# A change to a kernel

A Trainium2 kernel in raw Bass. Each change is traced through the code before it is run; then its result is given, and at the end why.

## The kernel

This version passes the check below. Parts that the changes do not touch are left out, as marked.

~~~python
import math
from contextlib import ExitStack
import concourse.bass as bass
from concourse import mybir
F32, BF16, FP16 = mybir.dt.float32, mybir.dt.bfloat16, mybir.dt.float16
I32, I16, F8 = mybir.dt.int32, mybir.dt.int16, mybir.dt.float8e4
BYTES = {F32: 4, BF16: 2, FP16: 2, I32: 4, I16: 2, F8: 1}
ALU = mybir.AluOpType
ACT = mybir.ActivationFunctionType
AX = mybir.AxisListType.X
ROP = bass.bass_isa.ReduceOp
ds = bass.ds
P = 128
N = 4096
NT = N // P
CH = 512
NC = N // CH
HEADS = 3
RB = 1024
NRB = N // RB
HB = 4
CW = 1024
NW = N // CW
TS = 4
AS = 4
# ... lines 26 to 31 stand in the diff
SHIFT = 713.0 / 64.0
PART = KL * HEADS
POISON = float(2.0 ** 60)
CLEAN = float(2.0 ** 40)
LN2 = math.log(2.0)
LN2_HI = 355.0 / 512.0
LN2_LO = LN2 - LN2_HI
ROUND = float(1.5 * 2 ** 23)
# ... lines 40 to 46 left out
C_ID, C_OFF, C_ONE, C_SD, C_SC, C_KK, C_PR, C_SG, C_AV, C_ST, C_END = (
# ... lines 48 to 50 left out
def build(nc, a, out):
    with ExitStack() as ctx:
# ... lines 53 to 56 left out
        def sb(name, shape, dt, kb=None):
            size = BYTES[dt] * math.prod(shape[1:])
            if kb is None:
                off = small[0]
                small[0] = (off + size + 63) // 64 * 64
                assert small[0] <= R
            else:
                off = R + int(kb * KB)
            return nc.alloc_sbuf_tensor_at(name, shape, dt, offset=off)
# ... lines 66 to 69 left out
        class Chain:
            def __init__(self, eng, s, start=0):
                self.eng, self.s, self.start, self.n = eng, s, start, 0
            def link(self, ins):
                ins.then_inc(self.s, 1)
                self.n += 1
                self.eng.wait_ge(self.s, self.start + self.n)
# ... lines 77 to 79 left out
        selD, selCf = cst[:, C_SD:C_SD + 6], cst[:, C_SC:C_SC + 6]
# ... lines 81 to 84 left out
        selC = sb("selC", [P, 6], BF16)
        dpt = sb("dpt", [P, 2 * NT * HEADS], F32)
        wm = sb("wm", [P, 2 * NT * HEADS], F32)
        lev = sb("lev", [P, KL], F32)
# ... lines 89 to 91 left out
        zero = sb("zero", [P, CH], BF16)
        xT = sb("xT", [P, N], F32, 0)
        hT = sb("hT", [P, N], F32, 16)
# ... lines 95 to 97 left out
        sqT = [sb(f"sqT{i}", [P, CH], F32, kb) for i, kb in enumerate((48, 50, 120, 122))]
# ... lines 99 to 105 left out
        uvx = sb("uvx", [P, NT, 3, 6], BF16, 193.25)
        negs = sb("negs", [P, NT], F32, 194.5)
        Pb = sb("Pb", [P, N], BF16, 144)
        zs = sb("zs", [P, NT, 18], F32, 144)
        z6 = sb("z6", [P, NT, 6], F32, 147)
# ... lines 111 to 135 stand in the diff
        Tt = [sb(f"Tt{i}", [P, HEADS + 1, 2, P], BF16, 48 + 2 * i) for i in range(AS)]
        ss = [sb(f"ss{i}", [P, HEADS, RB], BF16, 64 + 6 * i) for i in range(2)]
        ph = [sb(f"ph{i}", [P, HEADS, RB], BF16, 76 + 6 * i) for i in range(2)]
        pl = [sb(f"pl{i}", [P, HEADS, RB], BF16, 88 + 6 * i) for i in range(2)]
        KR = sb("KR", [P, HEADS, N], I16, 100)
# ... lines 141 to 148 left out
        gR = [sb(f"gR{i}", [P, CH], F32, 40 + 2 * i) for i in range(2)]
        gZ = [sb(f"gZ{i}", [P, CH], F32, 44 + 2 * i) for i in range(2)]
        gM = [sb(f"gM{i}", [P, CH], F32, 48 + 2 * i) for i in range(2)]
        gU = [sb(f"gU{i}", [P, CH], F32, 52 + 2 * i) for i in range(2)]
# ... lines 153 to 186 left out
        psum = ctx.enter_context(nc.psum_tensor("psum", [P, NC, CH], F32))
        flat = psum[:, :, :].rearrange("p b c -> p (b c)")
        hT_d = dram("hT_d", [P, N], F32)
# ... lines 190 to 198 left out
        dve_steps, dve_lv, dve_ffn0, dve_gru, dve_ffn1 = S("dve_steps", "dve_lv", "dve_ffn0", "dve_gru", "dve_ffn1")
# ... lines 200 to 207 left out
        range_l, range_g, groups_ok, frac_ok, wm_ok = S(
            "range_l", "range_g", "groups_ok", "frac_ok", "wm_ok")
        lv_cap, lv_exp, lv_w, lv_sum, lv_copied, lv_ind, lv_sel = S(
            "lv_cap", "lv_exp", "lv_w", "lv_sum", "lv_copied", "lv_ind", "lv_sel")
        ly_in, ly_mask, ly_sum, ly_diag, ly_w, ly_cap, ly_exp, lv_all, dve_ly = S(
            "ly_in", "ly_mask", "ly_sum", "ly_diag", "ly_w", "ly_cap", "ly_exp", "lv_all", "dve_ly")
        kr_ok, kr_out, den_out, den_back, rden_ok, rden_out = S(
            "kr_ok", "kr_out", "den_out", "den_back", "rden_ok", "rden_out")
        th_in, th_hi, th_lo = S("th_in", "th_hi", "th_lo")
# ... lines 217 to 241 left out
        def wide(q):
            return ds(q * CW, CW)
        block = ctx.enter_context(nc.Block())
        @block.sync
        def _(sp):
# ... lines 247 to 252 left out
            for n in range(MS, NT):
                if n == NT // 2:
                    sp.wait_ge(ln_done, 2)
                    sp.dma_start(hT_d, hT[:, :]).then_inc(spilled, 16)
# ... lines 257 to 259 left out
                sp.dma_start(diag_d.rearrange("(a b) -> a b", a=16),
                             bass.AP(adj.tensor, 0, [[256 * (N + 1), 16], [N + 1, 256]])).then_inc(x_in, 16)
            sp.wait_ge(nsign_ok, 1)
            nsign = sp.value_load(nsg[0:1, 0:1], min_val=1, max_val=2)
            with sp.If(nsign == 2):
# ... lines 265 to 281 stand in the diff
            sp.wait_ge(den_out, 16)
            sp.dma_start(den96[:, :], den_d.rearrange("i (a b) -> (i a) b", b=P)).then_inc(den_back, 16)
            sp.wait_ge(kr_out, 16)
            sp.dma_start(KR[:, :, :].rearrange("p i n -> p (i n)"),
                         kr_d.rearrange("i n -> (i n)").partition_broadcast(P)).then_inc(kr_out, 16)
            with sp.Fori(0, nsign) as sg:
                with sp.Fori(0, NT // TS) as i:
                    for s in range(TS):
                        sp.wait_ge(t_lo, sg * NT + TS * i + s + TS + 1)
                        sp.dma_start(T_d[ds((sg * NT + TS * i + s) * P, P), :],
                                     tb[s][:, :, :, :].rearrange("p h l f -> p (h l f)")).then_inc(t_out[s], 16)
            for s in range(TS):
                sp.wait_ge(t_out[s], nsign * (16 * NT // TS) + 16)
# ... lines 295 to 300 left out
            with sp.Fori(0, NRB) as rb:
                with sp.Fori(0, nsign) as sg:
                    with sp.Fori(0, NT // AS) as i:
                        for s in range(AS):
                            n = (rb * nsign + sg) * NT + AS * i + s
# ... lines 306 to 309 left out
                            sp.dma_start(Tt[s][:, :, :, :].rearrange("p h l f -> p (h l f)"),
                                         T_d[ds((sg * NT + AS * i + s) * P, P), :]).then_inc(a_in[s], 16)
# ... lines 312 to 320 left out
            def ffn_loads(k, nE, nF):
# ... lines 322 to 334 left out
                def weights(q, e):
                    sp.dma_start(mB[e][:, :], mk_d[k][e, ds(q * CW, CW)].partition_broadcast(P)).then_inc(mB_in[e // 2], 16)
# ... lines 337 to 357 left out
            with sp.Fori(1, NT // 4) as i:
                for s in range(4):
                    sp.wait_ge(l_lo, 4 * i + s - 3)
                    sp.dma_start(A4[s][:, :], adj[ds((4 * i + s) * P, P), :]).then_inc(l_in[s], 16)
# ... lines 362 to 365 left out
            sp.wait_ge(spilled, 16)
        @block.gpsimd
        def _(pool):
            pool.wait_ge(range_l, 1)
# ... lines 370 to 379 stand in the diff
                pool.wait_ge(es_out, HEADS * rb + HEADS + 1)
                for q in range(rb * RB // CH, (rb + 1) * RB // CH):
                    c = slice(q * CH, (q + 1) * CH)
                    pool.tensor_tensor(esT[:, c], esT[:, c], esP[:, 1, c], ALU.add).then_inc(es_add, 1)
                    pool.wait_ge(es_add, q + 1)
                    pool.tensor_tensor(esT[:, c], esT[:, c], esP[:, 2, c], ALU.add).then_inc(es_ok, 1)
            for rb in range(NRB):
                with pool.Fori(0, nsign) as sg:
                    for lo, hi in ((0, rb * TPB), (rb * TPB, rb * TPB + TPB), (rb * TPB + TPB, NT)):
                        if lo == hi:
                            continue
                        with pool.Fori(lo // AS, hi // AS) as i:
                            for s in range(AS):
                                n = (rb * nsign + sg) * NT + AS * i + s
                                pool.wait_ge(a_in[s], ((rb * nsign + sg) * (NT // AS) + i) * 32 + 32)
                                if lo == rb * TPB:
                                    blk = Ab[s][:, ds((AS * i + s - rb * TPB) * P, P)]
# ... lines 397 to 415 left out
            def bilinear_weights():
                pool.wait_ge(b_hi, 1)
                pool.tensor_tensor(bw2[1][:, :], bw2f[:, :], bw2[0][:, :], ALU.subtract).then_inc(b_w_lo, 1)
                pool.wait_ge(b_hi, 2)
                pool.tensor_tensor(bw1b[1][:, :], bw1[:, :], bw1b[0][:, :], ALU.subtract).then_inc(b_w_lo, 1)
# ... lines 421 to 427 left out
            def split_x(n, s):
                hi = Xb[0][:, ds(n, 1), :].rearrange("p o f -> p (o f)")
                pool.wait_ge(b_x_hi, n + 1)
                pool.tensor_tensor(Xb[1][:, ds(n, 1), :].rearrange("p o f -> p (o f)"), xf[s][:, :], hi,
                                   ALU.subtract).then_inc(b_x, 1)
# ... lines 433 to 442 left out
        def ln_scalar(act):
# ... lines 444 to 456 left out
            def turned_back(hf):
                act.wait_ge(ln_back, hf + 1)
                nc.scalar.activation(hT[:, hf * N // 2:(hf + 1) * N // 2], flat[:, hf * N // 2:(hf + 1) * N // 2],
                                     ACT.Copy).then_inc(ln_done, 1)
# ... lines 461 to 473 left out
        def lt_scalar(act, k, between=lambda: None):
            for q in range(NC):
# ... lines 476 to 478 left out
                nc.scalar.activation(sqT[q % 4][:, :], hc[:, q * CH:(q + 1) * CH],
# ... lines 480 to 484 left out
        def _(act):
            ln_scalar(act)
            act.wait_ge(nsign_ok, 1)
            nsign = act.value_load(nsg[0:1, 0:1], min_val=1, max_val=2)
            signed = act.value_load(nsg[0:1, 2:3], min_val=0, max_val=1)
            act.wait_ge(frac_ok, 1)
            nc.scalar.activation(wm[:, :], f6[:, :, :].rearrange("p s t -> p (s t)"), ACT.Exp).then_inc(wm_ok, 1)
# ... lines 492 to 509 stand in the diff
                with act.Fori(0, NT // TS) as i:
                    for s in range(TS):
                        n = sg * NT + TS * i + s
                        act.wait_ge(t_mul, n + TS + 1)
                        act.wait_ge(t_out[s], (sg * (NT // TS) + i) * 16 + 16)
                        nc.scalar.activation(tb[s][:, :, 0, :], tf[s][:, :, :], ACT.Copy).then_inc(t_hi, 1)
            act.sem_inc(a_relu, 1)
            def weigh(rb, m, s):
                t = AU * m + s
                n = rb * nsign * NT + t
# ... lines 520 to 526 stand in the diff
                    nc.scalar.activation(Ab[s % AS][:, :], Ab[s % AS][:, :], ACT.Relu,
                                         scale=sgnT[:, ds(t, 1)]).then_inc(a_relu, 1)
                act.wait_ge(a_relu, signed * (n + 1) + 1)
                act.wait_ge(a_prep, n + 1)
                act.wait_ge(a_mm, n + 1)
                nc.scalar.activation(Ahi[s % AS][:, :], Ab[s % AS][:, :], ACT.Copy).then_inc(a_hi, 1)
            def evacuate(rb):
                act.wait_ge(a_mm, (rb + 1) * nsign * NT + AS)
                nc.scalar.activation(nsT[:, rb * RB:(rb + 1) * RB], flat[:, HEADS * RB:], ACT.Copy).then_inc(ns_out, 1)
                nc.scalar.activation(esP[:, 2, rb * RB:(rb + 1) * RB], flat[:, 2 * RB:HEADS * RB],
                                     ACT.Copy).then_inc(ns_out, 1)
# ... lines 538 to 547 left out
            def gates(n, s):
                act.wait_ge(g_ps, n + 1)
                act.wait_ge(g_new, n + 1)
                nc.scalar.activation(gR[s][:, :], psum[:, 4 * s, :], ACT.Sigmoid,
                                     bias=gbr[:, s, 0:1]).then_inc(g_gate, 1)
                nc.scalar.activation(gZ[s][:, :], psum[:, 4 * s + 1, :], ACT.Sigmoid,
                                     bias=gbr[:, s, 1:2]).then_inc(g_gate, 1)
            def candidate(n, s):
                act.wait_ge(g_nin, n + 3)
                nc.scalar.activation(gM[s][:, :], gM[s][:, :], ACT.Tanh, bias=gruB[:, 2 * s, 2:3]).then_inc(g_tanh, 1)
# ... lines 558 to 565 left out
            def ffn_weights(k, nE, nF):
                act.wait_ge(r_in, 96 * (k + 1))
                for i in range(2):
                    nc.scalar.activation(fW[i][0][:, 0:nE * nF * P], fWs[i][:, 0:nE * nF * P],
                                         ACT.Copy).then_inc(fw_hi, 1)
            def ffn_scalar(k, nE, nF, func):
                for q in range(NC):
                    act.wait_ge(ln_done, 3 + NC * 2 * k + q)
                    nc.scalar.activation(hTp[0][:, q * CH:(q + 1) * CH], hT[:, q * CH:(q + 1) * CH],
                                         ACT.Copy).then_inc(fh_hi, 1)
                act.sem_inc(act_done[k], 2)
                ring, hold = (9, 8)[k], (3, 4)[k]
                def high(q, j):
                    act.wait_ge(act_done[k], q * (nE * nF) + 2 + j + 1)
                    act.wait_ge(down_done[k], q * nE + (j - ring) // nF + hold + 1)
                    nc.scalar.activation(hidp[j % ring][:, 0, :], hid[j % HB][:, :],
                                         ACT.Copy).then_inc(hid_hi[k], 1)
                def hidden(q, j):
                    act.wait_ge(hid_lo[k], q * (nE * nF) + j + 1)
                    act.wait_ge(up_done[k], q * (nE * nF) + j + 1)
                    nc.scalar.activation(hid[j % HB][:, :], flat[:, j % 2 * CW:j % 2 * CW + CW], func,
                                         bias=fB1[:, j:j + 1]).then_inc(act_done[k], 1)
# ... lines 588 to 594 left out
                nc.scalar.activation(rs[:, 3, :], rs[:, 2, :], ACT.Exp).then_inc(r_exp, 1)
                for b in range(4):
                    act.wait_ge(r_tr, 4 * k + b + 1)
                    half = N // 2 + b % 2 * (N // 4)
                    nc.scalar.activation(mk8[:, b * N // 4:(b + 1) * N // 4], flat[0:NE, half:half + N // 4],
                                         ACT.Copy).then_inc(r_mk8, 1)
# ... lines 601 to 612 left out
            nc.scalar.activation(bw2[0][:, :], bw2f[:, :], ACT.Copy).then_inc(b_hi, 1)
            nc.scalar.activation(bw1b[0][:, :], bw1[:, :], ACT.Copy).then_inc(b_hi, 1)
            for q in range(NC):
                act.wait_ge(ln_done, 3 + NC + q)
                nc.scalar.activation(h3b[0][:, q * CH:(q + 1) * CH], hT[:, q * CH:(q + 1) * CH],
                                     ACT.Copy).then_inc(b_hi, 1)
            act.wait_ge(b_node_ok, 1)
            act.sem_inc(b_prod_a, 2)
            def scaled_products(n, s):
                act.wait_ge(b_ps, n + 1)
                act.wait_ge(b_half, n + 1)
                for k in range(K1 // 2):
                    last = nc.scalar.activation(
                        prod[s][:, :, k], psum[:, 4 * s + k // 4, k % 4 * P:k % 4 * P + P], ACT.Copy,
                        scale=nodek[:, ds(n, 1), k:k + 1].rearrange("p o k -> p (o k)"))
                last.then_inc(b_prod_a, 1)
            def high_x(n, s):
                act.wait_ge(b_sum, n + 3)
                nc.scalar.activation(Xb[0][:, ds(n, 1), :].rearrange("p o f -> p (o f)"), xf[s][:, :],
                                     ACT.Copy).then_inc(b_x_hi, 1)
# ... lines 633 to 641 left out
            with act.Fori(0, NT // 4) as i:
                for s in range(4):
                    act.wait_ge(l_in[s], i * 16 + 16)
                    act.wait_ge(l_mm, 4 * i + s + 1)
                    nc.scalar.activation(A4hi[s][:, :], A4[s][:, :], ACT.Copy).then_inc(l_hi, 1)
# ... lines 647 to 658 left out
        def lt_tensor(pe, k):
# ... lines 660 to 667 left out
            for q in range(NC):
                pe.wait_ge(lt_squared, NC * k + q + 1)
                for t in range(4):
                    last = nc.tensor.matmul(psum[:, 0, 4 * q + t:4 * q + t + 1], sqT[q % 4][:, t * P:(t + 1) * P],
                                            mean[:, 0:1], start=(q == 0 and t == 0), stop=True,
                                            skip_group_check=True)
# ... lines 674 to 681 left out
        def _(pe):
# ... lines 683 to 698 left out
            for b in range(2):
                nc.tensor.matmul(psum[:, b, 0:288], zero[:, 0:P], zero[:, 0:288], start=True, stop=False,
                                 skip_group_check=True)
            def sums(mask, uv, done):
                for t in range(NT):
                    last = nc.tensor.matmul(psum[:, t // 16, 18 * (t % 16):18 * (t % 16) + 18],
                                            mask(t * P, P), uv,
                                            start=False, stop=False, skip_group_check=True)
# ... lines 707 to 717 left out
            with pe.If(nsign == 2):
                with pe.Fori(0, NT) as t:
                    pe.wait_ge(x_mask, t + 2)
                    sums(lambda c, w: Pb[:, c:c + w], uvx[:, ds(t, 1), :, :].rearrange("p o a b -> p (o a b)"), x_sum)
            pe.wait_ge(groups_ok, 1)
            groups = pe.value_load(nsg[0:1, 1:2], min_val=1, max_val=1 << 20)
            def levels(mask, w, done):
                for q in range(NC):
                    last = nc.tensor.matmul(psum[:, q, :], w,
                                            mask(q * CH, CH), start=False, stop=False,
# ... lines 728 to 739 stand in the diff
                        pe.wait_ge(ly_mask, g * NT + t + 2)
# ... lines 741 to 756 stand in the diff
                    pe.wait_ge(t_lo, n + 1)
                    pe.wait_ge(t_mul, n + 1)
                    nc.tensor.transpose(psum[:, s, HEADS * P:], hT[:, t * P:(t + 1) * P], ident)
                    for w, (x, y) in enumerate(((0, 0), (0, 1), (1, 0))):
                        last = nc.tensor.matmul(psum[:, s, 0:HEADS * P], hTs[x][:, t * P:(t + 1) * P],
                                                gwb[y][:, :], start=(w == 0), stop=(w == 2))
                    last.then_inc(t_ps, 1)
            pe.sem_inc(a_mm, AS)
            pe.wait_ge(t_lo, nsign * NT + TS)
# ... lines 766 to 872 left out
            for t in range(NT):
# ... lines 874 to 876 left out
                for w, (x, y) in enumerate(((0, 0), (0, 1), (1, 0))):
                    last = nc.tensor.matmul(psum[:, 0, K1 * t:K1 * t + K1], h3b[x][:, t * P:(t + 1) * P],
                                            bw1b[y][:, :], start=(t == 0 and w == 0), stop=True,
                                            skip_group_check=True)
# ... lines 881 to 898 left out
            for q in range(NC):
                nc.tensor.matmul(psum[:, q, :], wb[:, :], hT[:, q * CH:(q + 1) * CH], start=True, stop=False,
                                 skip_group_check=True)
            pe.wait_ge(b_x, NT + 2)
            pe.sem_inc(l_mm, 4)
            with pe.Fori(0, NT // 4) as i:
                for s in range(4):
# ... lines 906 to 908 left out
                    for w, mv in ((0, A4hi), (0, A4lo), (1, A4hi)):
                        for q in range(NC):
                            last = nc.tensor.matmul(psum[:, q, :], Xb[w][:, ds(n, 1), :].rearrange("p o f -> p (o f)"),
                                                    mv[s][:, q * CH:(q + 1) * CH], start=False, stop=False,
                                                    skip_group_check=True)
# ... lines 914 to 917 left out
        def _(dve):
# ... lines 919 to 934 left out
            def ln_vector():
                def centred(hf):
# ... lines 937 to 941 left out
                    V.tensor_tensor(hn[:, t, :], ps, stat[:, 1, t].unsqueeze(2).to_broadcast([P, 16, P]),
                                    ALU.subtract).then_inc(ln_centred, 1)
# ... lines 944 to 967 left out
            def low_weights(k, nE, nF):
                for i in range(2):
                    dve.wait_ge(fw_hi, 2 * k + i + 1)
                    V.tensor_tensor(fW[i][1][:, 0:nE * nF * P], fWs[i][:, 0:nE * nF * P],
                                    fW[i][0][:, 0:nE * nF * P], ALU.subtract).then_inc(f_lo, 1)
            def lt_vector(k, between=lambda: None):
                for q in range(NC):
                    xq = slice(q * CH, (q + 1) * CH)
                    dve.wait_ge(lt_mean, NC * k + q + 1)
                    V.tensor_tensor(hc[:, xq], xT[:, xq], psum[:, q, :], ALU.subtract).then_inc(lt_centred, 1)
# ... lines 978 to 981 left out
                inverse_root(slice(0, NT)).then_inc(ln_normed, 1)
                for q in range(NC):
                    xq = slice(q * CH, (q + 1) * CH)
                    dve.wait_ge(ln_back, 3 + NC * k + q)
                    V.tensor_tensor(hT[:, xq], hc[:, xq], psum[:, q, :], ALU.mult).then_inc(ln_done, 1)
# ... lines 987 to 1023 left out
            with dve.If(nsign == 2):
                with dve.Fori(0, NT) as t:
# ... lines 1026 to 1030 left out
                    V.tensor_scalar(Pb[:, :], Ar[0][:, :], 0.0, None, ALU.is_lt).then_inc(x_mask, 1)
# ... lines 1032 to 1038 left out
            for sg in range(2):
                e3 = e6[:, sg, :].rearrange("p (t h) -> p t h", h=HEADS)
                c.link(V.scalar_tensor_tensor(out=e3, in0=z4[:, :, sg, :], scalar=SLOPE, in1=z4[:, :, sg, :],
# ... lines 1042 to 1045 left out
            c.link(V.tensor_scalar(q6[:, :, :], e6[:, :, :], 1.0 / LN2, None, ALU.mult))
            c.link(V.tensor_scalar(q6[:, :, :], q6[:, :, :], ROUND, None, ALU.add))
            c.link(V.tensor_scalar(q6[:, :, :], q6[:, :, :], -ROUND, None, ALU.add))
            c.link(V.scalar_tensor_tensor(out=f6[:, :, :], in0=q6[:, :, :], scalar=-LN2_HI, in1=e6[:, :, :],
                                          op0=ALU.mult, op1=ALU.add))
            V.scalar_tensor_tensor(out=f6[:, :, :], in0=q6[:, :, :], scalar=-LN2_LO, in1=f6[:, :, :],
                                   op0=ALU.mult, op1=ALU.add).then_inc(frac_ok, 1)
# ... lines 1053 to 1055 left out
            for sg in range(2):
                d3 = dpt[:, sg * NT * HEADS:(sg + 1) * NT * HEADS].rearrange("p (t h) -> p t h", h=HEADS)
                c.link(V.tensor_tensor(d3, q6[:, sg, :].rearrange("p (t h) -> p t h", h=HEADS),
                                       sm[:, 3:6].unsqueeze(1).to_broadcast([P, NT, HEADS]), ALU.subtract))
            c.link(V.tensor_scalar(dpt[:, :], dpt[:, :], 1.0 / LEVEL, None, ALU.mult))
            c.link(V.tensor_reduce(sm[:, 8:9], dpt[:, :], AX, ALU.min))
            V.tensor_scalar(sm[:, 6:7], sm[:, 8:9], -1.0, None, ALU.mult).then_inc(range_l, 1)
            dve.wait_ge(range_g, 2)
# ... lines 1064 to 1100 stand in the diff
                        V.tensor_tensor(blk, blk, offd, ALU.mult).then_inc(ly_diag, 1)
# ... lines 1102 to 1127 stand in the diff
                def scaled(t, s):
                    dve.wait_ge(t_ps, sg * NT + t + 1)
                    dve.wait_ge(t_lo, sg * NT + t + 1)
                    V.scalar_tensor_tensor(
                        out=tf[s][:, :, :], in0=psum[:, s, :].rearrange("p (h f) -> p h f", f=P),
                        scalar=sgn[:, ds(sg, 1)],
                        in1=wm4[:, ds(sg * NT + t, 1), :].rearrange("p o h -> p (o h)").unsqueeze(2)
                        .to_broadcast([P, HEADS + 1, P]),
                        op0=ALU.mult, op1=ALU.mult).then_inc(t_mul, 1)
                def low(t, s):
                    dve.wait_ge(t_hi, sg * NT + t + 1)
                    V.tensor_tensor(tb[s][:, :, 1, :], tf[s][:, :, :], tb[s][:, :, 0, :],
                                    ALU.subtract).then_inc(t_lo, 1)
                scaled(0, 0)
                with dve.Fori(0, NT // TS - 1) as i:
                    for s in range(TS):
                        scaled(TS * i + s + 1, (s + 1) % TS)
                        low(TS * i + s, s)
                for s in range(TS):
                    if s < TS - 1:
                        scaled(NT - TS + s + 1, s + 1)
                    low(NT - TS + s, s)
# ... lines 1150 to 1157 left out
            def weighted_parts(rb, m, s):
# ... lines 1159 to 1161 left out
                V.tensor_tensor(Alo[s % AS][:, :], Ab[s % AS][:, :], Ahi[s % AS][:, :], ALU.subtract).then_inc(a_lo, 1)
                dve.wait_ge(a_s, n + 1)
                dve.wait_ge(a_mm, n + 3)
                V.tensor_tensor(ph[s % 2][:, :, :], ss[s % 2][:, :, :],
                                Ahi[s % AS][:, :].unsqueeze(1).to_broadcast([P, HEADS, RB]), ALU.mult).then_inc(a_ph, 1)
                dve.wait_ge(a_lo, n + AS + 1)
                V.tensor_tensor(pl[s % 2][:, :, :], ss[s % 2][:, :, :],
                                Alo[s % AS][:, :].unsqueeze(1).to_broadcast([P, HEADS, RB]), ALU.mult).then_inc(a_pl, 1)
# ... lines 1170 to 1216 left out
            def ffn_vector(k, nE, nF):
# ... lines 1218 to 1222 left out
                for q in range(NC):
                    c_q = slice(q * CH, (q + 1) * CH)
                    dve.wait_ge(fh_hi, NC * k + q + 1)
                    V.tensor_tensor(hTp[1][:, c_q], hT[:, c_q], hTp[0][:, c_q], ALU.subtract).then_inc(f_lo, 1)
                dve.wait_ge(r_ps, k + 1)
                ps = psum[:, 0, 0:NT * NE].rearrange("p (t e) -> p t e", e=NE)
                V.tensor_tensor(lg[:, :, :], ps, rb2[:, 0, :].unsqueeze(1).to_broadcast(T), ALU.add).then_inc(r_sel, 1)
# ... lines 1230 to 1242 left out
                V.tensor_tensor(rs[:, 2, :], rs[:, 1, :], rs[:, 0, :], ALU.subtract).then_inc(r_sel, 1)
# ... lines 1244 to 1250 left out
                def high(q, e):
# ... lines 1252 to 1255 left out
                    def lo(j):
# ... lines 1257 to 1262 left out
                        V.tensor_tensor(hidp[j % ring][:, 1, :], hid[j % HB][:, :], hidp[j % ring][:, 0, :],
                                        ALU.subtract).then_inc(hid_lo[k], 1)
# ... lines 1265 to 1269 left out
                def weighted(q, e, f):
                    xq, p = xT[:, wide(q)], e - (nE - NE)
                    if p >= 0 and p % 2 == 0:
                        dve.wait_ge(mB_in[p // 2], (k * NW + q + 1) * 32)
                    dve.wait_ge(down_done[k], q * nE + hold + e + 1)
                    y = flat[:, (2 + e % 2) * CW:(3 + e % 2) * CW]
                    if p < 0:
                        f.link(V.scalar_tensor_tensor(out=xq, in0=y, scalar=fB2[:, e:e + 1], in1=xq,
                                                      op0=ALU.add, op1=ALU.add))
                    else:
                        f.link(V.scalar_tensor_tensor(out=yT[e % 2][:, :], in0=y, scalar=fB2[:, e:e + 1],
                                                      in1=mB[p][:, :], op0=ALU.add, op1=ALU.mult))
                        f.link(V.tensor_tensor(xq, xq, yT[e % 2][:, :], ALU.add))
                    dve.sem_inc(y_used[k], 1)
                def chunk(q, more):
                    f = Chain(dve, fsem, q * per)
# ... lines 1286 to 1298 left out
            for q in range(NC):
                c_q = slice(q * CH, (q + 1) * CH)
                dve.wait_ge(b_hi, q + 3)
                V.tensor_tensor(h3b[1][:, c_q], hT[:, c_q], h3b[0][:, c_q], ALU.subtract).then_inc(b_split, 1)
# ... lines 1303 to 1307 left out
            def products(n, s):
                dve.wait_ge(b_ps, n + 1)
                dve.wait_ge(b_half, n + 1)
                V.tensor_tensor(prod[s][:, :, K1 // 2:].rearrange("p f k -> p k f"),
                                psum[:, 4 * s + 2:4 * s + 4, :].rearrange("p b (k f) -> p (b k) f", f=P),
                                nodek[:, ds(n, 1), K1 // 2:].rearrange("p o k -> p (o k)").unsqueeze(2)
                                .to_broadcast([P, K1 // 2, P]), ALU.mult).then_inc(b_prod_d, 1)
# ... lines 1315 to 1328 left out
            with dve.Fori(0, NT // 4) as i:
                for s in range(4):
                    dve.wait_ge(l_hi, 4 * i + s + 1)
                    dve.wait_ge(l_mm, 4 * i + s + 1)
                    V.tensor_tensor(A4lo[s][:, :], A4[s][:, :], A4hi[s][:, :], ALU.subtract).then_inc(l_lo, 1)
# ... lines 1334 to 1341 left out
def kernel(**inputs):
# ... lines 1343 to 1358 left out
    for h in range(HEADS):
        for part in range(2):
            rows = slice(part * PART + h * KL, part * PART + (h + 1) * KL)
# ... lines 1362 to 1406 left out
~~~

## The check

Each version is built for the chip and then run in the instruction-level simulator with its race detector on. The run must end, and the outputs must be finite and agree with the reference within bounds. A version can fail by a data race, a semaphore race, a deadlock, NaN or inf, wrong values, a read of memory that it has not written, or a refusal by the build. The simulator fills memory that was never written with NaN and refuses most reads of bytes that still belong to an earlier tile. The race detector takes semaphore waits and drains, with what follows from them, as order. Queue order serves between TensorE's matmuls and transposes, except in the row-tile case below; on another engine it does not order a compute instruction's write after an earlier compute instruction's read, whatever the distance. It also counts as data races, when nothing orders them, two engines on one PSUM bank and 32-partition quadrant, reads included; two matmuls from different row tiles of one tiling mode into one bank and quadrant; and two Pool instructions in which different Q7 cores both read or both write the same 16 partitions, the cores being counted from each operand's start partition. A wait on an engine's compute instruction covers its earlier compute instructions. Most reads of SBUF or PSUM bytes last written under another tensor's name are refused, padding included.

## Change 1, to the kernel above

~~~diff
--- before.py
+++ after.py
@@ -26,6 +26,7 @@
 AU = 8
 MS = 4
 TPB = RB // P
+QT = 8
 LEVEL = 64
 KL = 21
 STEP = 55.5
@@ -111,25 +112,26 @@
         e6 = sb("e6", [P, 2, NT * HEADS], F32, 148)
         q6 = sb("q6", [P, 2, NT * HEADS], F32, 149)
         f6 = sb("f6", [P, 2, NT * HEADS], F32, 150)
-        lvU = sb("lvU", [P, NT * HEADS, KL], F32, 144)
-        lvE = sb("lvE", [P, NT * HEADS, KL], F32, 152)
-        lvW = sb("lvW", [P, NT * HEADS, KL], F32, 160)
-        lvP = sb("lvP", [P, NT * HEADS, KL], F32, 168)
+        lvU = sb("lvU", [P, QT * HEADS, KL], F32, 144)
+        lvW = sb("lvW", [P, QT * HEADS, KL], F32, 146)
+        lvE = [sb(f"lvE{i}", [P, QT * HEADS, KL], F32, 148 + 2 * i) for i in range(2)]
+        lvP = [sb(f"lvP{i}", [P, QT * HEADS, KL], F32, 152 + 2 * i) for i in range(2)]
+        rem = sb("rem", [P, 2 * NT * HEADS], F32, 144)
         lw = sb("lw", [P, NT, P], BF16, 176)
-        lsum = sb("lsum", [P, N], F32, 144)
-        lind = sb("lind", [P, N], BF16, 160)
+        lsr = [sb(f"lsr{i}", [P, CH], F32, 144 + 2 * i) for i in range(4)]
+        lir = [sb(f"lir{i}", [P, CH], BF16, 152 + i) for i in range(4)]
         acc6 = sb("acc6", [6, N], F32, 184)
         kr16 = sb("kr16", [6, N], I16, 144)
         den96 = sb("den96", [96, P], F32, 152)
-        cls = sb("cls", [P, 2 * NT * HEADS], F32, 164)
-        rem = sb("rem", [P, 2 * NT * HEADS], F32, 165)
-        pow2 = sb("pow2", [P, 2 * NT * HEADS], BF16, 166)
-        gw = sb("gw", [P, HEADS * P], F32, 168)
-        gwb = [sb(f"gwb{i}", [P, HEADS * P], BF16, 169.5 + .75 * i) for i in range(2)]
-        hTs = [sb(f"hTs{i}", [P, N], BF16, 32 + 8 * i) for i in range(2)]
-        wm4 = sb("wm4", [P, 2 * NT, HEADS + 1], F32, 180)
+        pow2 = sb("pow2", [P, 2 * NT * HEADS], BF16, 159)
+        cls = sb("cls", [P, 2 * NT * HEADS], F32, 200)
+        wm4 = sb("wm4", [P, 2 * NT, HEADS + 1], F32, 200.75)
+        hT2 = sb("hT2", [P, N], F32, 128)
+        gw = sb("gw", [P, HEADS * P], F32, 156)
+        gwb = [sb(f"gwb{i}", [P, HEADS * P], BF16, 157.5 + .75 * i) for i in range(2)]
+        hTs = [sb(f"hTs{i}", [P, N], BF16, 160 + 8 * i) for i in range(2)]
         tf = [sb(f"tf{i}", [P, HEADS + 1, P], F32, 124 + 2 * i) for i in range(TS)]
-        tb = [sb(f"tb{i}", [P, HEADS + 1, 2, P], BF16, 172 + 2 * i) for i in range(TS)]
+        tb = [sb(f"tb{i}", [P, HEADS + 1, 2, P], BF16, 132 + 2 * i) for i in range(TS)]
         Ab = [sb(f"Ab{i}", [P, RB], F32, 4 * i) for i in range(AS)]
         Ahi = [sb(f"Ahi{i}", [P, RB], BF16, 32 + 2 * i) for i in range(AS)]
         Alo = [sb(f"Alo{i}", [P, RB], BF16, 40 + 2 * i) for i in range(AS)]
@@ -265,17 +267,20 @@
                 with sp.Fori(0, NT) as t:
                     sp.wait_ge(x_mask, t + 1)
                     sp.dma_start(Ar[0][:, :], adj[ds(t * P, P), :]).then_inc(x_in2, 16)
+            sp.wait_ge(frac_ok, 1)
+            sp.dma_start(hT2[:, :], hT_d).then_inc(th_in, 16)
+            sp.dma_start(gw[:, :], a["gatW"]).then_inc(th_in, 16)
             sp.wait_ge(groups_ok, 1)
             groups = sp.value_load(nsg[0:1, 1:2], min_val=1, max_val=1 << 20)
             with sp.If(nsign == 2):
+                sp.wait_ge(th_lo, 2)
                 with sp.Fori(0, groups) as g:
                     with sp.Fori(0, NT) as t:
-                        sp.wait_ge(ly_w, g + 1)
+                        sp.wait_ge(ly_w, 4 * g + 4)
                         sp.wait_ge(ly_mask, g * NT + t + 1)
                         sp.dma_start(Ar[0][:, :], adj[ds(t * P, P), :]).then_inc(ly_in, 16)
             sp.wait_ge(lv_all, groups)
             sp.dma_start(hT[:, :], hT_d).then_inc(th_in, 16)
-            sp.dma_start(gw[:, :], a["gatW"]).then_inc(th_in, 16)
             sp.wait_ge(kr_ok, 1)
             sp.dma_start(den_d, acc6[3:6, :]).then_inc(den_out, 16)
             sp.dma_start(kr_d, kr16[0:3, :]).then_inc(kr_out, 16)
@@ -370,10 +375,15 @@
             pool.partition_all_reduce(sm[:, 3:6], sm[:, 0:3], P, ROP.max).then_inc(range_g, 1)
             pool.wait_ge(range_l, 2)
             pool.partition_all_reduce(sm[:, 7:8], sm[:, 6:7], P, ROP.max).then_inc(range_g, 1)
+            pool.memset(acc6[:, :], 0.0).then_inc(range_g, 1)
+            pool.wait_ge(th_in, 32)
+            pool.wait_ge(lv_w, NT // QT)
+            pool.tensor_copy(gwb[0][:, :], gw[:, :]).then_inc(th_hi, 1)
             pool.wait_ge(th_hi, 1)
             pool.tensor_tensor(gwb[1][:, :], gw[:, :], gwb[0][:, :], ALU.subtract).then_inc(th_lo, 1)
+            pool.tensor_copy(hTs[0][:, :], hT2[:, :]).then_inc(th_hi, 1)
             pool.wait_ge(th_hi, 2)
-            pool.tensor_tensor(hTs[1][:, :], hT[:, :], hTs[0][:, :], ALU.subtract).then_inc(th_lo, 1)
+            pool.tensor_tensor(hTs[1][:, :], hT2[:, :], hTs[0][:, :], ALU.subtract).then_inc(th_lo, 1)
             pool.wait_ge(nsign_ok, 1)
             nsign = pool.value_load(nsg[0:1, 0:1], min_val=1, max_val=2)
             def head_sums(rb):
@@ -492,18 +502,21 @@
             act.wait_ge(groups_ok, 1)
             groups = act.value_load(nsg[0:1, 1:2], min_val=1, max_val=1 << 20)
             with act.Fori(0, groups) as g:
-                act.wait_ge(lv_cap, g + 1)
-                nc.scalar.activation(lvE[:, :, :], lvE[:, :, :], ACT.Exp, scale=LEVEL * LN2).then_inc(lv_exp, 1)
+                def exponent(sign_cap, sign_exp):
+                    for k in range(NT // QT):
+                        act.wait_ge(sign_cap, 4 * g + k + 1)
+                        nc.scalar.activation(lvE[k % 2][:, :, :], lvE[k % 2][:, :, :], ACT.Exp,
+                                             scale=LEVEL * LN2).then_inc(sign_exp, 1)
+                exponent(lv_cap, lv_exp)
+                act.wait_ge(frac_ok, g + 2)
+                nc.scalar.activation(pow2[:, :], rem[:, :], ACT.Exp, scale=LEVEL * LN2).then_inc(wm_ok, 1)
                 with act.If(nsign == 2):
-                    act.wait_ge(ly_cap, g + 1)
-                    nc.scalar.activation(lvE[:, :, :], lvE[:, :, :], ACT.Exp, scale=LEVEL * LN2).then_inc(ly_exp, 1)
+                    exponent(ly_cap, ly_exp)
                 act.wait_ge(lv_all, g + 1)
-                nc.scalar.activation(lsum[:, 0:N // 2], flat[:, 0:N // 2], ACT.Copy).then_inc(lv_copied, 1)
-            act.wait_ge(frac_ok, 2)
-            nc.scalar.activation(pow2[:, :], rem[:, :], ACT.Exp, scale=LEVEL * LN2).then_inc(wm_ok, 1)
-            act.wait_ge(th_in, 32)
-            nc.scalar.activation(gwb[0][:, :], gw[:, :], ACT.Copy).then_inc(th_hi, 1)
-            nc.scalar.activation(hTs[0][:, :], hT[:, :], ACT.Copy).then_inc(th_hi, 1)
+                for q in range(NC):
+                    if q >= 4:
+                        act.wait_ge(lv_sel, NC * g + q - 3)
+                    nc.scalar.activation(lsr[q % 4][:, :], psum[:, q, :], ACT.Copy).then_inc(lv_copied, 1)
             for s in range(TS):
                 act.sem_inc(t_out[s], 16)
             with act.Fori(0, nsign) as sg:
@@ -520,7 +533,7 @@
                 act.wait_ge(a_pl, n + 1)
                 for h in range(HEADS):
                     last = nc.scalar.activation(ss[s % 2][:, h, :], KR[:, h, rb * RB:(rb + 1) * RB], ACT.Sigmoid,
-                                                scale=STEP, bias=dpt[:, ds(t * HEADS + h, 1)])
+                                                scale=STEP, bias=cls[:, ds(t * HEADS + h, 1)])
                 last.then_inc(a_s, 1)
                 with act.If(nsign == 2):
                     act.wait_ge(a_prep, n + 1)
@@ -728,12 +741,15 @@
                                             skip_group_check=True)
                 last.then_inc(done, 1)
             with pe.Fori(0, groups) as g:
-                pe.wait_ge(lv_w, g + 1)
-                pe.wait_ge(lv_ind, 3 * g + 1)
+                pe.wait_ge(lv_ind, 24 * g + 1)
                 for q in range(NC):
                     nc.tensor.matmul(psum[:, q, :], zero[:, 0:P], zero[:, :], start=True, stop=False,
                                      skip_group_check=True)
                 for t in range(NT):
+                    if t % QT == 0:
+                        pe.wait_ge(lv_w, 4 * g + t // QT + 1)
+                        nc.tensor.matmul(psum[:, 0, 0:1], zero[:, 0:P], zero[:, 0:1], start=False, stop=False,
+                                         skip_group_check=True)
                     levels(lambda c, w: keep[:, t * N + c:t * N + c + w], lw[:, t, :], lv_sum)
                 with pe.If(nsign == 2):
                     with pe.Fori(0, NT) as t:
@@ -741,16 +757,14 @@
                         levels(lambda c, w: Pb[:, c:c + w], lw[:, ds(t, 1), :].rearrange("p o c -> p (o c)"), ly_sum)
                 nc.tensor.matmul(psum[:, 0, 0:1], zero[:, 0:P], zero[:, 0:1], start=False, stop=False,
                                  skip_group_check=True).then_inc(lv_all, 1)
-                pe.wait_ge(lv_ind, 3 * g + 3)
-                pe.wait_ge(lv_copied, g + 1)
                 for q in range(NC):
-                    nc.tensor.matmul(psum[0:6, q, :], selC[:, :], lind[:, q * CH:(q + 1) * CH], start=True,
-                                     stop=False)
-                    last = nc.tensor.matmul(psum[0:6, q, :], selD, lsum[:, q * CH:(q + 1) * CH], start=False,
-                                            stop=True)
-                last.then_inc(lv_sel, 1)
-            pe.wait_ge(kr_ok, 1)
+                    pe.wait_ge(lv_ind, 24 * g + (3 * q + 2 if q else 3))
+                    nc.tensor.matmul(psum[0:6, q, :], selC[:, :], lir[q % 4][:, :], start=True, stop=False)
+                    nc.tensor.matmul(psum[0:6, q, :], selD, lsr[q % 4][:, :], start=False,
+                                     stop=True).then_inc(lv_sel, 1)
+            pe.wait_ge(lv_ind, 24 * groups + 1)
             pe.wait_ge(th_lo, 2)
+            pe.wait_ge(th_in, 48)
             with pe.Fori(0, nsign) as sg:
                 for t in range(NT):
                     n, s = sg * NT + t, t % TS
@@ -1064,37 +1078,58 @@
             c.link(V.tensor_scalar(sm[:, 13:14], sm[:, 7:8], 1.0 / KL, 0.51, ALU.mult, ALU.add))
             c.link(V.tensor_scalar(sm[:, 13:14], sm[:, 13:14], 1.0, None, ALU.max))
             c.link(V.tensor_copy(lev[:, :], kk))
-            c.link(V.memset(acc6[:, :], 0.0))
             c.link(V.memset(lw[:, :, 2 * PART:P], 0.0))
             V.tensor_copy(nsg[:, 1:2], sm[:, 13:14]).then_inc(groups_ok, 1)
             dve.wait_ge(groups_ok, 1)
             dve.wait_ge(wm_ok, 1)
             groups = dve.value_load(nsg[0:1, 1:2], min_val=1, max_val=1 << 20)
-            LVSTEPS = 8
+            LVSTEPS = 30
             dve.sem_inc(ly_mask, 1)
             dve.sem_inc(lv_ind, 1)
-            def level_weights(l, sg, cap, exp, nexp, last):
-                dp = dpt[:, sg * NT * HEADS:(sg + 1) * NT * HEADS].unsqueeze(2).to_broadcast([P, NT * HEADS, KL])
-                w = wm[:, sg * NT * HEADS:(sg + 1) * NT * HEADS].unsqueeze(2).to_broadcast([P, NT * HEADS, KL])
-                lb = lev[:, :].unsqueeze(1).to_broadcast([P, NT * HEADS, KL])
-                l.link(V.tensor_tensor(lvU[:, :, :], dp, lb, ALU.add))
-                V.tensor_scalar(lvE[:, :, :], lvU[:, :, :], 0.0, None, ALU.min).then_inc(cap, 1)
-                l.link(V.tensor_scalar(lvP[:, :, :], lvU[:, :, :], 0.0, POISON, ALU.is_gt, ALU.mult))
-                dve.wait_ge(exp, nexp)
-                l.link(V.tensor_tensor(lvW[:, :, :], lvE[:, :, :], w, ALU.mult))
-                l.link(V.tensor_tensor(lvW[:, :, :], lvW[:, :, :], lvP[:, :, :], ALU.add))
-                W = lvW[:, :, :].rearrange("p (t h) k -> p t (h k)", h=HEADS)
-                U = lvU[:, :, :].rearrange("p (t h) k -> p t (h k)", h=HEADS)
-                PZ = lvP[:, :, :].rearrange("p (t h) k -> p t (h k)", h=HEADS)
-                l.link(V.tensor_copy(lw[:, :, 0:PART], W))
-                l.link(V.tensor_tensor(U, W, lw[:, :, 0:PART], ALU.subtract))
-                V.tensor_tensor(lw[:, :, PART:2 * PART], U, PZ, ALU.add).then_inc(last, 1)
+            def level_weights(l, sg, g, cap, exp, last):
+                rows = QT * HEADS
+                wide = [P, rows, KL]
+                def bounded(k):
+                    th = slice(sg * NT * HEADS + k * rows, sg * NT * HEADS + (k + 1) * rows)
+                    l.link(V.tensor_tensor(lvU[:, :, :], dpt[:, th].unsqueeze(2).to_broadcast(wide),
+                                           lev[:, :].unsqueeze(1).to_broadcast(wide), ALU.add))
+                    V.tensor_scalar(lvE[k % 2][:, :, :], lvU[:, :, :], 0.0, None, ALU.min).then_inc(cap, 1)
+                    l.link(V.tensor_scalar(lvP[k % 2][:, :, :], lvU[:, :, :], 0.0, POISON, ALU.is_gt, ALU.mult))
+                    dve.wait_ge(cap, 4 * g + k + 1)
+                def weighted(k):
+                    th = slice(sg * NT * HEADS + k * rows, sg * NT * HEADS + (k + 1) * rows)
+                    high = lw[:, QT * k:QT * k + QT, 0:PART]
+                    dve.wait_ge(exp, 4 * g + k + 1)
+                    if k:
+                        dve.wait_ge(last, 4 * g + k)
+                    l.link(V.tensor_tensor(lvW[:, :, :], lvE[k % 2][:, :, :],
+                                           wm[:, th].unsqueeze(2).to_broadcast(wide), ALU.mult))
+                    l.link(V.tensor_tensor(lvW[:, :, :], lvW[:, :, :], lvP[k % 2][:, :, :], ALU.add))
+                    W = lvW[:, :, :].rearrange("p (t h) k -> p t (h k)", h=HEADS)
+                    PZ = lvP[k % 2][:, :, :].rearrange("p (t h) k -> p t (h k)", h=HEADS)
+                    l.link(V.tensor_copy(high, W))
+                    l.link(V.tensor_tensor(W, W, high, ALU.subtract))
+                    V.tensor_tensor(lw[:, QT * k:QT * k + QT, PART:2 * PART], W, PZ, ALU.add).then_inc(last, 1)
+                bounded(0)
+                for k in range(NT // QT):
+                    if k + 1 < NT // QT:
+                        bounded(k + 1)
+                    weighted(k)
             with dve.Fori(0, groups) as g:
                 l = Chain(dve, dve_lv, g * LVSTEPS)
-                level_weights(l, 0, lv_cap, lv_exp, g + 1, lv_w)
+                level_weights(l, 0, g, lv_cap, lv_exp, lv_w)
+                dve.wait_ge(lv_w, 4 * g + 4)
+                l.link(V.tensor_scalar(cls[:, :], dpt[:, :], 63.0 / 128.0, ROUND, ALU.add, ALU.add))
+                l.link(V.tensor_scalar(cls[:, :], cls[:, :], -ROUND, None, ALU.add))
+                V.tensor_tensor(rem[:, :], dpt[:, :], cls[:, :], ALU.subtract).then_inc(frac_ok, 1)
+                dve.wait_ge(wm_ok, g + 2)
+                l.link(V.tensor_scalar(cls[:, :], cls[:, :], STEP, SHIFT, ALU.mult, ALU.add))
+                l.link(V.memset(wm4[:, :, :], 1.0))
+                l.link(V.tensor_tensor(wm4[:, :, 0:HEADS], wm[:, :].rearrange("p (t h) -> p t h", h=HEADS),
+                                       pow2[:, :].rearrange("p (t h) -> p t h", h=HEADS), ALU.mult))
                 with dve.If(nsign == 2):
                     dve.wait_ge(lv_sum, (g + 1) * NT)
-                    level_weights(Chain(dve, dve_ly, g * 6), 1, ly_cap, ly_exp, g + 1, ly_w)
+                    level_weights(Chain(dve, dve_ly, g * 24), 1, g, ly_cap, ly_exp, ly_w)
                     with dve.Fori(0, NT) as t:
                         blk = Ar[0][:, ds(t * P, P)]
                         dve.wait_ge(ly_in, (g * NT + t) * 16 + 16)
@@ -1102,26 +1137,25 @@
                         dve.wait_ge(ly_diag, g * NT + t + 1)
                         dve.wait_ge(ly_sum, g * NT + t + 1)
                         V.tensor_scalar(Pb[:, :], Ar[0][:, :], 0.0, None, ALU.is_lt).then_inc(ly_mask, 1)
-                dve.wait_ge(lv_all, g + 1)
-                l.link(V.tensor_copy(lsum[:, N // 2:], flat[:, N // 2:]))
                 l.link(V.tensor_scalar(lev[:, :], lev[:, :], float(KL), None, ALU.add))
-                dve.wait_ge(lv_copied, g + 1)
-                V.tensor_scalar(lind[:, :], lsum[:, :], CLEAN, None, ALU.is_lt).then_inc(lv_ind, 1)
-                V.scalar_tensor_tensor(out=lsum[:, :], in0=lsum[:, :], scalar=CLEAN, in1=lsum[:, :],
-                                       op0=ALU.is_lt, op1=ALU.mult).then_inc(lv_ind, 1)
-                dve.wait_ge(lv_sel, g + 1)
-                V.tensor_tensor(acc6[:, :], acc6[:, :], flat[0:6, :], ALU.add).then_inc(lv_ind, 1)
-                dve.wait_ge(lv_ind, 3 * g + 4)
+                dve.wait_ge(range_g, 3)
+                def cleaned(q):
+                    dve.wait_ge(lv_copied, NC * g + q + 1)
+                    V.tensor_scalar(lir[q % 4][:, :], lsr[q % 4][:, :], CLEAN, None, ALU.is_lt).then_inc(lv_ind, 1)
+                    V.scalar_tensor_tensor(out=lsr[q % 4][:, :], in0=lsr[q % 4][:, :], scalar=CLEAN,
+                                           in1=lsr[q % 4][:, :], op0=ALU.is_lt, op1=ALU.mult).then_inc(lv_ind, 1)
+                def gathered(q):
+                    c_q = slice(q * CH, (q + 1) * CH)
+                    dve.wait_ge(lv_sel, NC * g + q + 1)
+                    V.tensor_tensor(acc6[:, c_q], acc6[:, c_q], psum[0:6, q, :], ALU.add).then_inc(lv_ind, 1)
+                cleaned(0)
+                for q in range(1, NC):
+                    cleaned(q)
+                    gathered(q - 1)
+                gathered(NC - 1)
+                dve.wait_ge(lv_ind, 24 * g + 25)
                 assert l.n == LVSTEPS, l.n
             V.tensor_scalar(kr16[:, :], acc6[:, :], -1.0, 30000.0, ALU.add, ALU.min).then_inc(kr_ok, 1)
-            c.link(V.tensor_scalar(cls[:, :], dpt[:, :], 63.0 / 128.0, ROUND, ALU.add, ALU.add))
-            c.link(V.tensor_scalar(cls[:, :], cls[:, :], -ROUND, None, ALU.add))
-            V.tensor_tensor(rem[:, :], dpt[:, :], cls[:, :], ALU.subtract).then_inc(frac_ok, 1)
-            dve.wait_ge(wm_ok, 2)
-            c.link(V.tensor_scalar(dpt[:, :], cls[:, :], STEP, SHIFT, ALU.mult, ALU.add))
-            c.link(V.memset(wm4[:, :, :], 1.0))
-            c.link(V.tensor_tensor(wm4[:, :, 0:HEADS], wm[:, :].rearrange("p (t h) -> p t h", h=HEADS),
-                                   pow2[:, :].rearrange("p (t h) -> p t h", h=HEADS), ALU.mult))
             dve.sem_inc(t_lo, TS)
             dve.sem_inc(t_mul, TS)
             with dve.Fori(0, nsign) as sg:
~~~

### Trace

1. Hunks in order.
   - Constants: QT=8.
   - Buffers: lvU/lvW/lvE/lvP shrink to quarter size at 144..156; lsum/lind become rings lsr (144..152) and lir (152..156). cls and wm4 move to 200 and 200.75, pow2 to 159, gw/gwb to 156..159, hTs to 160..176, tb to 132..140. New hT2 is at 128..144 and rem at 144.
   - SP: loads hT2 and gw after `frac_ok` 1; the `hT` reload stays after `lv_all`; all three increment th_in. For nsign 2 there is a wait on th_lo 2.
   - Pool: memset of acc6, and the high copies of gw and hT2 (formerly ACT).
   - ACT: exponents in quarters, pow2 inside the group loop, an eight-step lsr copy, bias from cls.
   - PE: waits per quarter, a zero matmul, selection per bank.
   - DVE: quartered level_weights, cls/rem/wm4 inside the loop, cleaned/gathered pipeline, LVSTEPS 30.

2. Space. One quarter buffer is 24·21·4 = 2016 B, under 2 KiB. lsr is 512·4 = 2 KiB, lir 1 KiB, gw 1536 B, each gwb 768 B (157.5, 158.25, ending at 159), pow2 384 B at 159, hTs 8 KiB each (160, 168, ending at 176 where lw begins). wm4 is 64·4·4 = 1 KiB, ending at 201.75. The value of R and the late esT/esP/nsT addresses are left out, so the total cannot be formed; nothing printed contradicts it.

3. Do the DVE counts agree? bounded links 2 and weighted links 4, so four quarters give 24, matching `g * 24` for dve_ly. The main chain adds cls twice, the scaled cls, the memset, wm4 and lev: 24+6 = 30 = LVSTEPS. The assert holds.

4. Can bounded(k+1) overwrite something in use? Its first lvU write follows `dve.wait_ge(cap, ...)` and the lvP link, so both reads of lvU are over. Its link on lvU then covers the unlinked last operation of weighted(k-1), the last reader of lvP[(k+1)%2]. lvE[(k+1)%2] was read by a linked multiply. lvW in weighted(k) is guarded by `dve.wait_ge(last, 4 * g + k)`; for k=0 the bounded links cover it. ACT's in-place Exp waits for cap 4g+k+1 and DVE waits for exp 4g+k+1. Ordered.

5. rem, pow2, cls. frac_ok is 1 before the loop and g+2 after group g's rem; ACT waits `g + 2` and raises wm_ok to g+2, which DVE awaits before rewriting cls. rem shares bytes with lvU, but DVE has waited for lv_w 4g+4 before it and for ACT's read after it. Values match the old formula, with the biased result now in cls, which the sigmoid reads.

6. lv_ind in group 0: start 1; cleaned(0) gives 3; cleaned(1) 5; gathered(0) 6; cleaned(2) 8; gathered(1) 9; cleaned(7) 23; gathered(6) 24; gathered(7) 25. PE waits 3 for q=0, 5 for q=1, 8 for q=2, 23 for q=7. The group ends at 25 = 24·0+25, and the next begins at 24·1+1. The counts fit.

7. Ring reuse: ACT at q=4 waits lv_sel 8g+1, after PE read lsr[0] and lir[0]; PE's wait on lv_ind came after DVE's accesses. DVE's second write of lir[0] waits lv_copied 5, itself behind lv_sel 1. No cycle: lv_sel 1 needs only cleaned(0) and lv_copied 1. In PSUM, PE writes bank q only after lv_ind shows ACT's copy of that bank read; DVE reads bank q after lv_sel q+1 while PE is at bank q+1. No shared bank.

8. In cleaned, the second instruction rewrites lsr in place after the first read it, with no wait. Is this a write after a read on DVE? It is the same pair of instructions, lind then lsum in place, as in the removed lines, adjacent and with the same access pattern. The Trainium skill does not say that such a pair is ordered. The pair is unaltered apart from size, so some weight stays on it but not much.

9. PE's early zeroing matmuls now wait only for lv_ind 24g+1. At g=0 that is a `sem_inc`, and PE has already passed `pe.wait_ge(groups_ok, 1)`, put on a later DVE instruction, so DVE's earlier PSUM reads are over. The per-quarter lv_w waits 4g+1..4g+4 match four increments, and DVE writes other lw rows meanwhile. The added zero matmul adds 0 to bank 0.

10. Pool. acc6 is cleared after range_l 2, and DVE waits range_g 3 before gathered; Pool needs no th_in before that. tensor_copy and tensor_tensor use SBUF only, legal on Pool. For nsign 2, SP waits th_lo 2, which needs lv_w 4 and th_in 32, neither of which needs SP again. No deadlock.

11. tf (124..132) and tb (132..140) lie over hT2. They are written only after t_ps, and PE waits `th_lo` 2 first, after Pool's reads of hT2. Ordered.

12. th_in. SP issues `hT2` (+16) and `gw` (+16), then later `hT` (+16). Pool waits `pool.wait_ge(th_in, 32)`; PE waits 48. Must the 32 come from hT2 and gw? It must if the hT DMA is issued only after Pool's wait has passed. SP's lines between are `wait_ge(groups_ok, 1)`, the nsign==2 branch, and `wait_ge(lv_all, groups)`. In the branch, `sp.wait_ge(th_lo, 2)` gives that order. With nsign 1 the branch is skipped.

13. Does lv_all imply it with nsign 1? lv_all is PE's; PE waits lv_w and lv_ind; DVE waits lv_exp, wm_ok, lv_copied, lv_sel and range_g 3; ACT waits lv_cap, frac_ok, lv_all and lv_sel. Of Pool's increments only range_g 3 appears, and it precedes the th_in wait. Nothing waits on th_in, th_hi or th_lo before the hT DMA.

14. So three DMAs may be in flight on th_in, and 32 can be met by gw plus hT, or by a mixture of engine increments, with hT2 not landed. Being on one SP queue does not help: the Trainium skill, DMA page, says completion is not FIFO per issuing engine and that two DMAs in flight on one semaphore can fill each other's count. In the old code both increments of th_in were needed for its only wait, 32. The new third increment is unordered with that wait.

15. Which nsign runs? The inputs are not printed. The resident keep mask serves sign 1 while the second sign rereads adj for every group, which suggests that nsign 1 is the ordinary case.

16. Weighing: counts, rings, PSUM banks and deadlock close on printed lines. The open fault is the th_in wait of 32 beside an unordered third increment whenever nsign is 1; the resulting reads of hT2 and gw would be data races only in consequence. Unseen addresses and the nsign 2 case leave some room for a pass. The forecast is a semaphore race.

Verdict before the run: it fails with a semaphore race (chance of passing: 27 in 100).

### Result

The version failed with a semaphore race.

~~~text
SemaphoreRace: SP (I-385) increments semaphore 165:th_in from 32 to 48 and is not ordered after Pool (I-903)'s wait for it >= 32, which can be met by SP (I-334) (incremented it to 16), SP (I-335) (incremented it to 32) and also by SP (I-335) (incremented it to 32) and this update: on hardware the wait may pass after either.
~~~

## Trying a fix

Steps 12 to 14 found it: I-334 and I-335 are the hT2 and gw loads, I-385 the hT reload, I-903 Pool's wait for 32. SP needs Pool's th_lo 2 before the reload for either nsign. Separately, ACT's lsr[0] copy lacks a wait after its rem read.

~~~diff
--- before.py
+++ after.py
@@ -281,4 +281,5 @@
                         sp.dma_start(Ar[0][:, :], adj[ds(t * P, P), :]).then_inc(ly_in, 16)
             sp.wait_ge(lv_all, groups)
+            sp.wait_ge(th_lo, 2)
             sp.dma_start(hT[:, :], hT_d).then_inc(th_in, 16)
             sp.wait_ge(kr_ok, 1)
@@ -514,4 +515,5 @@
                     exponent(ly_cap, ly_exp)
                 act.wait_ge(lv_all, g + 1)
+                act.wait_ge(wm_ok, g + 2)
                 for q in range(NC):
                     if q >= 4:
~~~

The third th_in increment now follows Pool's wait through th_lo 2. Pool needs only lv_w 4 and the first two loads, so no cycle forms. With nsign 1, lv_all did not cover ACT's read of rem, which shares offset 144 with lsr[0]; wm_ok reaches g + 2 at that read. No count or space changes. Left-out addresses and the unwaited pair in cleaned keep some risk, but a pass is likelier. Chance of passing: 77 in 100.

The patched version passed the check.

The run confirms that both patched places together pass; the patched version was not run on a chip. The `th_lo` wait cures the reported fault. The `wm_ok` wait was not tested alone. "SP needs Pool's th_lo 2 before the reload for either nsign" overstates: with nsign 2 the branch already waits for it, and an SP wait for `th_in` 32 would also order the increment. Given up with nsign 1: the reload's possible overlap with Pool's `hT2` reads.

## Why change 1 failed

For a wait for at least a count, an increment left out of that count is safe when it is ordered after the wait, or after the increments that the wait counted. The check's semaphore race applies that rule. Before the change, two increments made up the single printed `th_in` wait of 32, so there was no third to stand in for either.

A chip could be harmed too: the Trainium skill's DMA page says completion is not FIFO per issuing engine and reports stale data when two DMAs in flight share a semaphore. Pool could then read an `hT2` that had not landed; no chip run shows it here.

The trace in hindsight. The forecast was right, and steps 12 to 14 decided it. Step 11 is wrong in part: "tf (124..132) and tb (132..140) lie over hT2", yet `hT2` starts at 128, so `tf[0]` and `tf[1]` (124..128) lie outside; its ordering argument stands. Step 5 weighs `rem` against `lvU` only. `lsr[0]`, also at 144, is written by ACT after ACT's read of `rem`, and with nsign 1 `lv_all` does not follow that read. By the check's rule this is likely a second race, but no run reported it; the patched version orders the pair with `wm_ok`. Step 16's claim that rings close overlooks it. Step 15 guessed nsign 1 without printed inputs; the message fits it. The pass shows that the checker accepts step 8's pair.

To carry over. When a change adds a further increment to a semaphore on which an engine waits for a smaller count, check on each branch that the increment is ordered after that wait, or after the increments that the wait counts.
